# A change to a kernel

A Trainium2 kernel in raw Bass. Each change is traced through the code before it is run; then its result is given, and at the end why.

## The inputs

From the reference program:

~~~python
kernel_name = 'mk_perceiver_d1_seqx_r4_85c551'
~~~

The reference program's inputs, by name, type and shape:

~~~text
x: float32 [64, 32, 256]
ctx_1024: float32 [64, 257, 256]
L0_xattn_Wq: float32 [256, 256]
L0_xattn_bq: float32 [256]
L0_xattn_Wk: float32 [256, 256]
L0_xattn_bk: float32 [256]
L0_xattn_Wv: float32 [256, 256]
L0_xattn_bv: float32 [256]
L0_attn_Wq: float32 [256, 256]
L0_attn_bq: float32 [256]
L0_attn_Wk: float32 [256, 256]
L0_attn_bk: float32 [256]
L0_attn_Wv: float32 [256, 256]
L0_attn_bv: float32 [256]
L0_attn_Wo: float32 [256, 256]
L0_attn_bo: float32 [256]
L0_ffn_gate_W: float32 [256, 8]
L0_ffn_W1: float32 [8, 256, 512]
L0_ffn_b1: float32 [8, 512]
L0_ffn_W2: float32 [8, 512, 256]
L0_ffn_b2: float32 [8, 256]
~~~

## The kernel

This version passes the check below. Parts that the changes do not touch are left out, as marked.

~~~python
from contextlib import ExitStack
import numpy as np
import concourse.bass as bass
from concourse import mybir
ALU = mybir.AluOpType
ACT = mybir.ActivationFunctionType
AX = mybir.AxisListType
F32 = mybir.dt.float32
BF16 = mybir.dt.bfloat16
I32 = mybir.dt.int32
U32 = mybir.dt.uint32
P = 128
B, T, D = 64, 32, 256
S = 257
H, DH = 16, 16
E, HID = 8, 512
N = B * T
GB = P // T
G = N // P
DC = D // P
# ... lines 21 to 37 left out
C_IDENT = 0
C_ROPE = C_IDENT + P
# ... lines 40 to 49 left out
C_UP_TO = C_EARLIER + P
C_END = C_UP_TO + E * E
def shape_constants():
    c = np.zeros((P, C_END), np.float32)
    p = np.arange(P)
    c[:, C_IDENT:C_IDENT + P] = np.eye(P)
# ... lines 56 to 72 left out
    c[:, C_UP_TO:C_END] = np.tri(E).reshape(1, E * E)
# ... lines 74 to 79 left out
class Group:
    def __init__(self, i, c):
        self.i, self.c, self.p = i, c, c % 2
    def count(self, before=0):
        return self.i * 2 + (self.c + 1 - before)
    def visits(self):
        return self.i + (self.c // 2 + 1)
    def index(self):
        return self.i * 2 + self.c
# ... lines 89 to 91 left out
    def index(self):
        return self.i * LOOK + self.c
    def count(self, before=0):
        return self.i * LOOK + (self.c + 1 - before)
# ... lines 96 to 99 left out
    def pair_visits(self, before=0):
# ... lines 101 to 112 left out
def wait(engine, semaphore, value):
    if not (isinstance(value, int) and value <= 0):
        engine.wait_ge(semaphore, value)
def pipeline(engine, slot):
    def groups(i, u, known):
        return [Group(i, u - lag) if not known or 0 <= 2 * i + u - lag < G else None for lag in (0, 1, 2, 3, -1)]
# ... lines 119 to 124 left out
def group(n):
    return Group(n // 2, n % 2)
# ... lines 127 to 132 left out
def wait_apart(engine, semaphore, value, passed):
    wait(engine, semaphore, value)
    if not isinstance(value, int):
        engine.sem_inc(passed, 1)
def perceiver_layer(nc, x, ctx, consts, slots_init, xWq, xbq, xWk, xbk, xWvT, xbv, WqT, bq, WkT, bk, WvT, bv, WoT, bo,
# ... lines 138 to 140 left out
    with ExitStack() as stack:
# ... lines 142 to 150 left out
        cst = sb("cst", [P, C_END])
        ident = cst[:, C_IDENT:C_IDENT + P]
        rope = cst[:, C_ROPE:C_ROPE + T]
        k_rope = cst[:, C_KROPE:C_KROPE + HQ * T].rearrange("p (h t) -> p h t", h=HQ)
        k_ropes = sb("k_ropes", [P, HQ, GB, T])
        tokens = cst[:, C_TOKEN:C_TOKEN + G * TOP * 2].rearrange("p (g k c) -> p g k c", g=G, k=TOP)
        causal_low = sb("causal_low", [P, T], BF16)
        query_rows = sb("query_rows", [P, P], BF16)
        vhead_mask = cst[:, C_VHEAD:C_VHEAD + HQ]
# ... lines 160 to 168 left out
        w_xv = sb("w_xv", [P, DC, D])
        w_q = sb("w_q", [P, DC, D])
        w_k = sb("w_k", [P, DC, D])
        w_v = sb("w_v", [P, DC, D])
        w_o = sb("w_o", [P, DC, D])
        b_cols = sb("b_cols", [P, 3, DC])
        xbv_rows = sb("xbv_rows", [P, D])
        bo_rows = sb("bo_rows", [P, D])
# ... lines 177 to 198 left out
        mixT = sb("mixT", [P, DC, P])
# ... lines 200 to 230 left out
        ones = sb("ones", [P, P], BF16)
# ... lines 232 to 266 left out
        turn = [ps("turn0"), ps("turn1")]
        xa = [ps("xa0"), ps("xa1")]
        pair = ps("sa01", (P, 2, 512))
        sa = [pair[:, 0], pair[:, 1], ps("sa2")]
        att = pair[:, :, 0:D].rearrange("p r (h k) -> p r h k", k=T)
        gp = ps("gp")
        exp_bank = [sa[2], gp]
        def turn_bank(t):
            return turn[0] if isinstance(t.i, int) and t.index() < EARLY else turn[t.pair]
        def down_bank(t):
            return turn[1] if isinstance(t.i, int) and t.index() < EARLY else exp_bank[t.pair]
        consts_in, xw_in, xb_in, sw_in, rows_in = (sem(n) for n in ("consts_in", "xw_in", "xb_in", "sw_in", "rows_in"))
# ... lines 279 to 284 left out
        names = ("stats1 mv1 eps1 rstd1 xn1 xn1T_ps xn1T_ready x_bv_ready qbk0 qkT_ps qkT_ready "
                 "turned ctxT_ready scores smax_ready ebias_ready probs_ready recip1 probsT_ps probsT_ready "
                 "mix_ps mix_ready mixT_ps mixT_ready xv_ps x1_ready "
                 "stats2 mv2 eps2 rstd2 xn2_ready xn2T_ps xn2T_ready x1_bo_ready k_ps q_ps v_ps qT_ready bvo_ps bo_ready last_ps last_ready "
# ... lines 289 to 310 left out
            rows = choice_rows[k * N + q * GC * P:k * N + (q + 1) * GC * P]
            engine.dma_start(choices[:, k, q * GC:(q + 1) * GC], rows.rearrange("(g p) d -> p g d", p=P)).then_inc(choice_loaded[q], 16)
        @block.sync
        def _(sp):
            sp.dma_start(raw_wq[:], xWq.rearrange("(c p) d -> p c d", p=P)).then_inc(xw_in, 16)
            sp.dma_start(raw_wk[:], xWk.rearrange("(c p) d -> p c d", p=P)).then_inc(xw_in, 16)
            def load_x(g):
                sp.dma_start(x_in[:, g.p], x[bass.ds(g.index() * P, P)]).then_inc(x_loaded[g.p], 16)
            def load_context(g):
                src = ctx[bass.ds(g.index() * GB, GB)]
                sp.dma_start(ctx_in[:, g.p].rearrange("p b s d -> p b (s d)"),
                             src[:, 0:S - 1].rearrange("b (p s) d -> p b (s d)", s=SK)).then_inc(ctx_loaded[g.p], 16)
            def load_last_rows(g):
                src = ctx[bass.ds(g.index() * GB, GB)]
                sp.dma_start(ctx_last[:, g.p], src[:, S - 1:S].broadcast_to([GB, T, D])).then_inc(last_loaded[g.p], 16)
            def load(g):
                if not (isinstance(g.i, int) and g.index() < 2):
                    sp.wait_ge(s["x_bv_ready"], g.count(2))
# ... lines 329 to 353 stand in the diff
            sp.wait_ge(constants_set, 2)
            sp.dma_start(normed_rows[N:N + P], exp_scaled[:, 0]).then_inc(spare_stored, 16)
            def store(d):
                sp.wait_ge(s["xn3_ready"], d.count())
                sp.dma_start(normed_rows[bass.ds(d.index() * P, P)], xn3[:, d.p]).then_inc(rows_stored[d.p], 16)
            def load_expert(a):
                src, w, weights_in = (W1, w1, w1_in) if a.p == 0 else (W2, w2, w2_in)
                e = bass.ds(a.i + a.c // 2, 1)
                sp.dma_start(w[:, e].rearrange("p e c n -> p (e c) n"), src[e].rearrange("e (c p) n -> p (e c) n", p=P)).then_inc(weights_in, 16)
                if a.p == 1:
                    sp.dma_start(b2_rows[:, e].rearrange("p e n -> p (e n)"), b2[e].broadcast_to([P, D])).then_inc(exp_b_in, 16)
            def slot(a, b, d, c, f):
                following = a is not None and not (isinstance(a.i, int) and a.index() + 2 >= G)
                if following:
                    load(Group(a.i, a.c + 2))
                run((store, d))
                if following:
                    load_last_rows(Group(a.i, a.c + 2))
                run((load_expert, a))
            pipeline(sp, slot)
            def first_slot(t):
                return sp.value_load(table[0:1, 1, bass.ds(t.index(), 1)], min_val=0, max_val=SLOTS - P)
            def load_ids(t, first):
                sp.dma_start(ids[:, t.slot], slots[bass.ds(first, P)]).then_inc(ids_loaded[t.slot], 16)
            load_expert(group(15))
            sp.wait_ge(s["table_ready"], 1)
            for sm in scattered:
                sp.wait_ge(sm, 16 * TOP * EARLY_GROUPS // 2)
# ... lines 382 to 384 left out
            sp.wait_ge(s["table_ready"], 2)
            for sm in scattered:
                sp.wait_ge(sm, 16 * TOP * G // 2)
            with sp.Fori(0, (TABLE - LOOK) // LOOK) as i:
                for c in range(LOOK):
                    t = Tile(i, c)
                    sp.wait_ge(scattered_out[t.pair], t.pair_visits() * 16)
                    load_ids(t.ahead(LOOK), first_slot(t.ahead(LOOK)))
            for n in range(TILES, TABLE):
                sp.wait_ge(ids_loaded[n % LOOK], 16 * (TABLE // LOOK))
            for n in (TILES - 2, TILES - 1):
                sp.wait_ge(scattered_out[n % 2], Tile(0, n).pair_visits() * 16)
            for q in range(COMBINE):
                load_choice(sp, 0, q)
            for q in range(COMBINE):
                sp.wait_ge(s["combined"], q + 1)
                sp.dma_start(out[q * GC * P:(q + 1) * GC * P].rearrange("(g p) d -> p g d", p=P),
                             x3[:, q * GC:(q + 1) * GC]).then_inc(out_stored, 16)
            sp.wait_ge(out_stored, 16 * COMBINE)
        @block.gpsimd
        def _(pool):
            nc.gpsimd.memset(ones[:], 1.0).then_inc(ones_set, 1)
            nc.gpsimd.memset(eps[:], LN_EPS)
            nc.gpsimd.memset(power[:], -0.5).then_inc(constants_set, 1)
            pool.wait_ge(constants_set, 1)
            nc.gpsimd.memset(exp_scaled[:, 0], 0.0).then_inc(constants_set, 1)
            nc.gpsimd.memset(routed_before[:], 0.0)
            pool.wait_ge(consts_in, 16)
            nc.gpsimd.tensor_copy(earlier[:], cst[:, C_EARLIER:C_EARLIER + P]).then_inc(tri_ready, 1)
            nc.gpsimd.tensor_copy(causal_low[:], cst[:, C_CAUSAL:C_CAUSAL + T]).then_inc(tri_ready, 1)
            nc.gpsimd.tensor_copy(query_rows[:], cst[:, C_QUERY:C_QUERY + P]).then_inc(tri_ready, 1)
            def rstd_of(g, n):
                pool.wait_ge(s[f"mv{n}"], g.count())
                nc.gpsimd.tensor_tensor(var_eps[:, n - 1], mean_var[:, n - 1, 1:2], eps[:], ALU.add).then_inc(s[f"eps{n}"], 1)
                pool.wait_ge(s[f"eps{n}"], g.count())
                nc.gpsimd.tensor_tensor(rstd[:, n - 1], var_eps[:, n - 1], power[:], ALU.pow).then_inc(s[f"rstd{n}"], 1)
            def residual1(g):
# ... lines 422 to 428 stand in the diff
            def with_scores(b):
                pool.wait_ge(s["att_ps"], b.count())
            def residual2(a):
                if isinstance(a.i, int) and a.index() == 0:
                    pool.wait_ge(s["bo_ready"], 1)
                pool.wait_ge(s["x1_ready"], a.count())
                nc.gpsimd.tensor_tensor(x1_bo[:, a.p], x1[:, a.p], bo_rows[:], ALU.add).then_inc(s["x1_bo_ready"], 1)
            def residual3(d):
                pool.wait_ge(s["xn3_ready"], d.count())
                nc.gpsimd.tensor_tensor(x3[:, bass.ds(d.index(), 1)], x2[:, d.p].unsqueeze(1), xn3[:, d.p].unsqueeze(1), ALU.add).then_inc(s["x3_ready"], 1)
            def scatter(c):
                if isinstance(c.i, int) and c.index() == 0:
                    pool.wait_ge(slots_empty, 16)
                pool.wait_ge(s["row_ready"], c.count())
                wait_apart(pool, s["place_slot_ready"], c.count(), pool_passed)
                for k in range(TOP):
                    nc.gpsimd.indirect_dma_start(
# ... lines 446 to 457 left out
            def gather(t):
                is_early = isinstance(t.i, int) and t.index() < EARLY
                rows = normed_rows[0:EARLY_GROUPS * P] if is_early else normed_rows
                if isinstance(t.i, int) and t.index() in (0, EARLY):
# ... lines 462 to 465 left out
                if isinstance(t.i, int) and RING <= t.index() < EARLY + RING:
# ... lines 467 to 493 left out
        def _(act):
            act.wait_ge(fused, 1)
            nc.scalar.activation(wqk[:], xa[0][:].rearrange("p (c d) -> p c d", c=DC), ACT.Copy, scale=SCALE).then_inc(fused_copied, 1)
# ... lines 497 to 504 left out
            def turned(g, b):
                act.wait_ge(s["turned"], g.count(1) * GB + (b + 1))
                nc.scalar.copy(ctxT[:, g.p, b, :, 0:S - 1], turn[(b + 1) // 2 % 2][:].rearrange("p (c k) -> p c k", c=DC)).then_inc(s["ctxT_ready"], 1)
            def turned_last(g):
                if isinstance(g.i, int) and g.index() == 0:
                    act.wait_ge(s["last_ps"], 1)
                    nc.scalar.copy(last_keysT[:], gp[:, 0:DC * B].rearrange("p (c b) -> p c b", c=DC)).then_inc(s["last_ready"], 1)
# ... lines 512 to 514 left out
            turned(Group(0, 0), 0)
            turned(Group(0, 0), 1)
            turned_last(Group(0, 0))
            turned(Group(0, 0), 2)
            turned(Group(0, 0), 3)
            def flat(ap):
                return ap[:].rearrange("p c t -> p (c t)")
            def norm1T(a):
                copy_out(flat(xn1T), xa[0], D, "xn1T_ps", "xn1T_ready", a)
            def norm2T(b):
                copy_out(flat(xn2T), sa[0], D, "xn2T_ps", "xn2T_ready", b)
            def norm3T(c):
                copy_out(flat(xn3T), gp, D, "xn3T_ps", "xn3T_ready", c)
            def queries(a):
                if isinstance(a.i, int) and a.index() == 0:
                    act.wait_ge(bias_copied, 3)
                with_bias(qkT, xa[1], bqk, "qkT_ps", "qkT_ready", a)
            def values(b):
                act.wait_ge(s["v_ps"], b.count())
                for r in range(HQ):
                    rows = slice(r * T, (r + 1) * T)
                    last = nc.scalar.copy(v_heads[rows, :, :, r, 0:DH].rearrange("p b c w -> p (b c) w"),
                                          sa[1][rows, D:2 * D].rearrange("p (n w) -> p n w", w=DH))
                last.then_inc(s["v_heads_ready"], 1)
            def cross_exp(a):
                act.wait_ge(s["ebias_ready"], a.count())
                nc.scalar.activation(probs[:], xa[0][:, 0:S], ACT.Exp, bias=ebias[:],
                                     accum_out=ssum[:, 0:1]).then_inc(s["probs_ready"], 1)
            def cross_probsT(a):
                copy_out(flat(probsT), xa[1], D, "probsT_ps", "probsT_ready", a)
            def cross_mixT(a):
                copy_out(flat(mixT), xa[0], D, "mixT_ps", "mixT_ready", a)
            def gates_exp(c):
                act.wait_ge(s["logit_bias_ready"], c.count())
                nc.scalar.activation(gate_exp[:], gp[:, 3 * P:3 * P + E], ACT.Exp, bias=logit_bias[:],
# ... lines 550 to 553 left out
            def self_weightsT(d):
                copy_out(flat(attT), sa[2], 512, "attT_ps", "attT_ready", d)
            def self_yT(d):
                copy_out(flat(yT), sa[2], D, "yT_ps", "yT_ready", d)
# ... lines 558 to 570 left out
            def relu(t):
                if isinstance(t.i, int) and 2 <= t.index() < EARLY:
# ... lines 573 to 580 left out
            def current_w1(t):
                if isinstance(t.i, int) and t.index() == 0:
                    act.wait_ge(w1_in, E * 16)
                    act.wait_ge(s["table_ready"], 1)
                if isinstance(t.i, int) and t.index() == EARLY:
# ... lines 586 to 588 left out
                nc.scalar.copy(w1_now[:, t.pair].unsqueeze(1), w1[:, bass.ds(e, 1)]).then_inc(s["w1_ready"], 1)
            def expert_xT(t):
                if isinstance(t.i, int) and 2 <= t.index() <= EARLY + 1:
# ... lines 592 to 613 left out
        def _(dve):
            dve.wait_ge(consts_in, 16)
            nc.vector.memset(v_heads[:], 0.0).then_inc(s["v_heads_zero"], 1)
            dve.wait_ge(s["v_heads_zero"], 1)
            nc.vector.tensor_copy(v_heads[:, :, :, :, DH].rearrange("p b c h -> p (b c) h"),
                                  vhead_mask.unsqueeze(1).broadcast_to([P, GB * H // HQ, HQ])).then_inc(s["v_heads_zero"], 1)
            def norm(g, n, src):
                nc.vector.bn_stats(stats[:, n - 1], src).then_inc(s[f"stats{n}"], 1)
# ... lines 622 to 624 left out
            def normed(g, n, src, dst, done):
                dve.wait_ge(s[f"rstd{n}"], g.count())
                nc.vector.tensor_scalar(dst, src, mean_var[:, n - 1, 0:1], rstd[:, n - 1], ALU.subtract, ALU.mult).then_inc(s[done], 1)
# ... lines 628 to 632 left out
            def bias_score(g):
                dve.wait_ge(s["xn1"], g.count())
                nc.vector.tensor_tensor_reduce(out=xn1_bk[:], in0=xn1[:, g.p], in1=wqbk_rows[:], scale=1.0, scalar=0.0,
                                               op0=ALU.mult, op1=ALU.add, accum_out=qbk[:, g.p, 0:1]).then_inc(s["qbk0"], 1)
            def bias_score_end(g):
                dve.wait_ge(s["qbk0"], g.count())
                nc.vector.tensor_tensor(qbk[:, g.p, 1:2], qbk[:, g.p, 0:1], bqbk[:], ALU.add)
            norm1(Group(0, 0))
            mean_of(Group(0, 0), 1)
            normed1(Group(0, 0))
            nc.vector.tensor_copy(k_ropes[:], k_rope.unsqueeze(2).broadcast_to([P, HQ, GB, T])).then_inc(s["k_ropes_ready"], 1)
            dve.wait_ge(s["k_ropes_ready"], 1)
            dve.wait_ge(fused_bias, 1)
            for dst, at, n in ((wqbk_rows, 0, D), (bqbk, D, 1), (bqk, D + 2, DC)):
                nc.vector.tensor_scalar(dst[:], gp[:, at:at + n], SCALE, None, ALU.mult).then_inc(bias_copied, 1)
            dve.wait_ge(bias_copied, 3)
            bias_score(Group(0, 0))
            bias_score_end(Group(0, 0))
# ... lines 651 to 659 left out
            def largest_experts(c):
                wait_apart(dve, s["top_gates_ready"], c.count(), dve_passed)
                nc.vector.max_index(top_experts[:], top_gates[:], gates[:]).then_inc(s["top_index"], 1)
                nc.vector.tensor_scalar(top_sum[:, 0:1], top_gates[:, 0:1], top_gates[:, 1:2], 1e-8, ALU.add, ALU.add).then_inc(s["top_sum_ready"], 1)
# ... lines 664 to 668 left out
            def chosen_rows(c):
                dve.wait_ge(s["top_expert_ready"], c.count())
                for k in range(TOP):
                    nc.vector.tensor_scalar(chosen[:, k], cst[:, C_EXPERT:C_EXPERT + E], top_expert[:, k:k + 1], None,
                                            ALU.is_equal).then_inc(s["chosen_ready"], 1)
            def routed_rows(c):
                dve.wait_ge(s["chosen_ready"], c.count() * TOP)
                nc.vector.tensor_tensor(routed[:], chosen[:, 0], chosen[:, 1], ALU.add).then_inc(s["routed_ready"], 1)
            def slot_rows(c):
# ... lines 678 to 680 left out
                nc.vector.tensor_copy(slot_row[:, c.p, :, 0:3:2].unsqueeze(1), tokens[:, bass.ds(c.index(), 1)]).then_inc(s["row_ready"], 1)
            def routed_sum(c):
                dve.wait_ge(s["routed_ready"], c.count())
                nc.vector.tensor_tensor(routed_before[:, 1 - c.p], routed_before[:, c.p], routed[:], ALU.add).then_inc(s["routed_sum"], 1)
            def gate_places(c):
                dve.wait_ge(s["rank_ps"], c.count())
                if isinstance(c.i, int) and c.index() == EARLY_GROUPS - 1:
                    nc.vector.tensor_scalar(counts[:], gp[0:1, 3 * P + 2 * E:3 * P + 3 * E], 1.0 - P, None, ALU.add).then_inc(s["table_step"], 1)
                if isinstance(c.i, int) and c.index() == G - 1:
                    nc.vector.tensor_copy(counts[:], gp[0:1, 3 * P + 2 * E:3 * P + 3 * E]).then_inc(s["table_step"], 1)
                nc.vector.tensor_tensor(places[:], gp[:, 3 * P + E:3 * P + 2 * E], cst[:, C_FIRST:C_FIRST + E], ALU.add).then_inc(s["places_ready"], 1)
            def own_places(c):
                dve.wait_ge(s["places_ready"], c.count())
                if isinstance(c.i, int) and c.index() > 0:
                    dve.wait_ge(s["place_slot_ready"], c.count(1))
                for k in range(TOP):
                    nc.vector.tensor_tensor_reduce(out=own_place[:, k], in0=chosen[:, k], in1=places[:], scale=1.0, scalar=0.0,
                                                   op0=ALU.mult, op1=ALU.add, accum_out=place[:, k:k + 1]).then_inc(s["place_ready"], 1)
            def own_slots(c):
                dve.wait_ge(s["place_ready"], c.count() * TOP)
# ... lines 701 to 707 stand in the diff
                        out=qT[:, k].rearrange("p (b t) -> p b t", b=GB),
                        in0=sa[1][:, k * P:(k + 1) * P].rearrange("p (b t) -> p b t", b=GB),
                        scalar=b_cols[:, 0, k:k + 1], in1=rope.unsqueeze(1).broadcast_to([P, GB, T]), op0=ALU.add, op1=ALU.mult)
                last.then_inc(s["qT_ready"], 1)
            def keys_of(b, k):
                dve.wait_ge(s["k_ps"], b.count())
                nc.vector.scalar_tensor_tensor(
                    out=k_heads[:, k], in0=sa[0][:, D + k * P:D + (k + 1) * P].unsqueeze(1).broadcast_to([P, HQ, P]),
                    scalar=b_cols[:, 1, k:k + 1], in1=k_ropes[:].rearrange("p h b t -> p h (b t)"),
                    op0=ALU.add, op1=ALU.mult).then_inc(s["k_heads_ready"], 1)
            def cross_largest(a):
                dve.wait_ge(s["scores"], a.count())
                nc.vector.tensor_reduce(smax[:], xa[0][:, 0:S], AX.X, ALU.max, negate=True).then_inc(s["smax_ready"], 1)
            def cross_bias(a):
                dve.wait_ge(s["smax_ready"], a.count())
                nc.vector.tensor_scalar(ebias[:], smax[:], qbk[:, a.p, 1:2], qbk[:, a.p, 1:2], ALU.subtract, ALU.add).then_inc(s["ebias_ready"], 1)
            def self_largest(b):
                dve.wait_ge(s["att_ps"], b.count())
                nc.vector.tensor_reduce(att_max[:].rearrange("p (r h) -> p r h", r=2), att, AX.X, ALU.max).then_inc(s["att_max_ready"], 1)
            def less_largest(b):
                dve.wait_ge(s["att_max_ready"], b.count())
                nc.vector.tensor_tensor(att_sub[:].rearrange("p (r h) k -> p r h k", r=2), att,
                                        att_max[:].rearrange("p (r h) -> p r h", r=2).unsqueeze(3).broadcast_to([P, 2, H // 2, T]),
                                        ALU.subtract).then_inc(s["att_sub_ready"], 1)
            def logits_largest(c):
                dve.wait_ge(s["logits_ps"], c.count())
                nc.vector.tensor_reduce(logit_bias[:], gp[:, 3 * P:3 * P + E], AX.X, ALU.max, negate=True).then_inc(s["logit_bias_ready"], 1)
            def cross_sum(a):
                dve.wait_ge(s["probs_ready"], a.count())
                nc.vector.reciprocal(ssum[:, 1:2], ssum[:, 0:1]).then_inc(s["recip1"], 1)
            def cross_mix(a):
                dve.wait_ge(last_loaded[a.p], a.visits() * 16)
                dve.wait_ge(s["mix_ps"], a.count())
                nc.vector.scalar_tensor_tensor(out=mix[:], in0=ctx_last[:, a.p], scalar=probs[:, S - 1:S],
# ... lines 742 to 755 stand in the diff
            def self_sums(d):
                heads = sa[2][:, 0:H * (DH + 1)].rearrange("p (h w) -> p h w", w=DH + 1)
                dve.wait_ge(s["y_ps"], d.count())
                nc.vector.reciprocal(att_scale[:], heads[:, :, DH]).then_inc(s["att_scale_ready"], 1)
            def self_scaled(d):
                heads = sa[2][:, 0:H * (DH + 1)].rearrange("p (h w) -> p h w", w=DH + 1)
                dve.wait_ge(s["att_scale_ready"], d.count())
                nc.vector.tensor_tensor(as_heads(y[:], H, DH), heads[:, :, 0:DH],
                                        att_scale[:].unsqueeze(2).broadcast_to([P, H, DH]), ALU.mult).then_inc(s["y_ready"], 1)
            def self_end(d):
                if isinstance(d.i, int) and d.index() >= 2:
                    dve.wait_ge(s["x3_ready"], d.count(2))
                dve.wait_ge(s["x1_bo_ready"], d.count())
                dve.wait_ge(s["o_ps"], d.count())
                nc.vector.tensor_tensor(x2[:, d.p], sa[2][:, 0:D], x1_bo[:, d.p], ALU.add).then_inc(s["x2_ready"], 1)
            def norm3(d):
                dve.wait_ge(s["x2_ready"], d.count())
# ... lines 773 to 775 left out
            def normed3(d):
                if not (isinstance(d.i, int) and d.index() < 2):
# ... lines 778 to 797 left out
            tile_number = cst[0:1, C_TILE:C_TILE + LATE]
            def tiles_of_experts(done):
                dve.wait_ge(s["table_step"], done + 1)
                nc.vector.tensor_tensor(started[:], counts[:].unsqueeze(2).broadcast_to([1, E, N // P]),
                                        cst[0:1, C_FULL:C_FULL + N // P].unsqueeze(1).broadcast_to([1, E, N // P]),
                                        ALU.is_gt).then_inc(s["table_step"], 1)
                dve.wait_ge(s["table_step"], done + 2)
                nc.vector.tensor_reduce(tile_count[:], started[:], AX.X, ALU.add).then_inc(s["table_step"], 1)
                dve.wait_ge(s["table_step"], done + 3)
                nc.vector.tensor_tensor(up_to[:], tile_count[:].unsqueeze(1).broadcast_to([1, E, E]),
                                        cst[0:1, C_UP_TO:C_UP_TO + E * E].rearrange("p (a b) -> p a b", a=E), ALU.mult).then_inc(s["table_step"], 1)
                nc.vector.tensor_scalar(row_skip[:], tile_count[:], -float(P), float(N), ALU.mult, ALU.add).then_inc(s["table_step"], 1)
                dve.wait_ge(s["table_step"], done + 4)
                nc.vector.tensor_reduce(tile_end[:], up_to[:], AX.X, ALU.add).then_inc(s["table_step"], 1)
                dve.wait_ge(s["table_step"], done + 6)
                return done + 6
            def tiles_passed(done, n):
                nc.vector.tensor_tensor(passed[:, 0:n], tile_number[:, 0:n].unsqueeze(2).broadcast_to([1, n, E]),
                                        tile_end[:].unsqueeze(1).broadcast_to([1, n, E]), ALU.is_ge).then_inc(s["table_step"], 1)
                dve.wait_ge(s["table_step"], done + 1)
                nc.vector.tensor_tensor(passed_rows[:, 0:n], passed[:, 0:n], row_skip[:].unsqueeze(1).broadcast_to([1, n, E]),
                                        ALU.mult).then_inc(s["table_step"], 1)
                nc.vector.tensor_reduce(tile_expert[:, 0, 0:n], passed[:, 0:n], AX.X, ALU.add).then_inc(s["table_step"], 1)
                dve.wait_ge(s["table_step"], done + 2)
                nc.vector.tensor_reduce(tile_row[:, 0, 0:n], passed_rows[:, 0:n], AX.X, ALU.add).then_inc(s["table_step"], 1)
                dve.wait_ge(s["table_step"], done + 4)
                return done + 4
            def early_table():
                done = tiles_passed(tiles_of_experts(0), EARLY)
                nc.vector.tensor_scalar(table[:, 0, 0:EARLY], tile_expert[:, 0, 0:EARLY], float(E - 1), None, ALU.min)
                nc.vector.scalar_tensor_tensor(out=table[:, 1, 0:EARLY], in0=tile_number[:, 0:EARLY], scalar=float(P), in1=tile_row[:, 0, 0:EARLY],
                                               op0=ALU.mult, op1=ALU.add).then_inc(s["table_ready"], 1)
                nc.vector.tensor_scalar(early_count[:], tile_end[:], float(EARLY), None, ALU.min).then_inc(s["table_step"], 1)
                dve.wait_ge(s["table_step"], done + 1)
                nc.vector.tensor_scalar(early_gain[:], early_count[:], -1.0, early_count[:, E - 1:E], ALU.mult, ALU.add).then_inc(s["table_step"], 1)
                nc.vector.tensor_scalar(tile_start[:], tile_number, early_count[:, 0:1], float(P), ALU.add, ALU.mult).then_inc(s["table_step"], 1)
# ... lines 834 to 836 left out
            def late_table():
                done = tiles_of_experts(EARLY_STEPS)
                nc.vector.tensor_tensor(tile_end[:], tile_end[:], early_count[:], ALU.subtract).then_inc(s["table_step"], 1)
                nc.vector.scalar_tensor_tensor(out=row_skip[:], in0=early_gain[:], scalar=float(P), in1=row_skip[:],
                                               op0=ALU.mult, op1=ALU.add).then_inc(s["table_step"], 1)
# ... lines 842 to 844 left out
                nc.vector.tensor_tensor(table[:, 1, EARLY:TABLE], tile_start[:], tile_row[:, 0, 0:LATE], ALU.add).then_inc(s["table_ready"], 1)
            def expert_of(t):
                return dve.value_load(table[0:1, 0, bass.ds(t.index(), 1)], min_val=0, max_val=E - 1)
            def hidden(t):
                if isinstance(t.i, int) and t.index() == 0:
                    dve.wait_ge(exp_b_in, (E + HID // P) * 16)
                e = expert_of(t)
                if isinstance(t.i, int) and 2 <= t.index() <= EARLY:
                    dve.wait_ge(s["hid_ready"], t.count(2))
                dve.wait_ge(s["hid_ps"], t.count())
                nc.vector.tensor_tensor(hid[:, t.pair].unsqueeze(1), xa[t.pair][:].rearrange("p (e c n) -> p e c n", e=1, c=HID // P),
                                        b1_cols[:, bass.ds(e, 1)].unsqueeze(3).broadcast_to([P, 1, HID // P, P]), ALU.add).then_inc(s["hid_biased"], 1)
# ... lines 857 to 860 left out
            def expert_out(t):
                e = expert_of(t)
                dve.wait_ge(s["exp_ps"], t.count())
                nc.vector.tensor_tensor(exp_out[:, t.pair].unsqueeze(1), down_bank(t)[:, 0:D].unsqueeze(1), b2_rows[:, bass.ds(e, 1)], ALU.add).then_inc(s["exp_out_ready"], 1)
# ... lines 865 to 892 left out
                (largest_gates, group(15)), (largest_experts, group(15)), (weights_sum, group(15)), (chosen_rows, group(15)),
                (slot_rows, group(15)), (routed_rows, group(15)), (expert_out, early(4)), (gate_places, group(15)), (own_places, group(15)),
                (own_slots, group(15)), (hidden, early(7)), (last_table, group(15)), (expert_out, early(5)), (hidden, early(8)),
                (hidden, early(9)), (expert_out, early(6)), (hidden, early(10)), (expert_out, early(7)), (routed_sum, group(15)),
                (expert_out, early(8)), (expert_out, early(9)), (hidden, early(11)), (expert_out, early(10)), (expert_out, early(11)),
                (hidden, early(12)))
            tiles(dve, step)
            dve.wait_ge(s["x3_ready"], G)
            for q in range(COMBINE):
                part = slice(q * GC, (q + 1) * GC)
                dve.wait_ge(choice_loaded[q], 16 * TOP)
                nc.vector.tensor_tensor(choices[:, 0, part], choices[:, 0, part], choices[:, 1, part], ALU.add).then_inc(s["first_added"], 1)
                dve.wait_ge(s["first_added"], q + 1)
                nc.vector.tensor_tensor(x3[:, part], x3[:, part], choices[:, 0, part], ALU.add).then_inc(s["combined"], 1)
        @block.tensor
        def _(pe):
            mm = nc.tensor.matmul
            def transposes(bank, src, n=DC):
# ... lines 911 to 925 stand in the diff
                wait(pe, s["ctxT_ready"], g.count(1) * 5 + (0, 0, 2, 1)[b])
                for c in range(DC):
                    for k in range(SK):
                        last = nc.tensor.transpose(turn[(b + 1) // 2 % 2][:, (c * SK + k) * P:(c * SK + k + 1) * P],
                                                   ctx_in[:, g.p, b, k, c * P:(c + 1) * P], ident)
                last.then_inc(s["turned"], 1)
            pe.wait_ge(xb_in, 48)
            for k in range(DC):
                bk_all = raw_b[:, 1, k:k + 1].broadcast_to([P, P])
                mm(gp[:, 0:D], bk_all, raw_wq[:, k], start=(k == 0), stop=(k == DC - 1))
            for k in range(DC):
                bk_all = raw_b[:, 1, k:k + 1].broadcast_to([P, P])
                mm(gp[:, D:D + 1], bk_all, raw_b[:, 0, k:k + 1], start=(k == 0), stop=(k == DC - 1))
            for m in range(DC):
                for k in range(DC):
                    last = mm(gp[:, D + 2 + m:D + 3 + m], raw_wk[:, k, m * P:(m + 1) * P], raw_b[:, 0, k:k + 1],
                              start=(k == 0), stop=(k == DC - 1))
            last.then_inc(fused_bias, 1)
            for b in range(GB):
                turn_context(Group(0, 0), b)
            pe.wait_ge(bias_copied, 3)
            for c in range(DC):
                last = nc.tensor.transpose(gp[:, c * B:(c + 1) * B], last_keys[:, c * P:(c + 1) * P], ident[0:B, 0:B])
            last.then_inc(s["last_ps"], 1)
            pe.wait_ge(fused_copied, 1)
            def project(bank, at, w, src):
                for m in range(DC):
                    for k in range(DC):
                        last = mm(bank[:, at + m * P:at + (m + 1) * P], w[:, k, m * P:(m + 1) * P], src[:, k],
                                  start=(k == 0), stop=(k == DC - 1))
                return last
            def norm1T(a):
                pe.wait_ge(s["xn1"], a.count())
                transposes(xa[0], xn1[:, a.p]).then_inc(s["xn1T_ps"], 1)
            def norm2T(b):
                wait(pe, s["att_sub_ready"], b.count(1))
                pe.wait_ge(s["xn2_ready"], b.count())
                transposes(sa[0], xn2[:]).then_inc(s["xn2T_ps"], 1)
            def norm3T(c):
                wait(pe, s["places_ready"], c.count(1))
                pe.wait_ge(s["xn3_ready"], c.count())
                transposes(gp, xn3[:, c.p]).then_inc(s["xn3T_ps"], 1)
            def queries(a):
                wait(pe, s["x1_ready"], a.count(1))
                pe.wait_ge(s["xn1T_ready"], a.count())
# ... lines 971 to 977 stand in the diff
            def self_keys(b):
                pe.wait_ge(s["xn2T_ready"], b.count())
                project(sa[0], D, w_k, xn2T).then_inc(s["k_ps"], 1)
            def self_values(b):
                wait_apart(pe, s["att_sub_ready"], b.count(), pe_passed)
                for j in range(GB):
                    for k in range(DC):
                        for r in range(HQ):
                            own_heads = w_v[:, k].rearrange("p (c r w) -> p c r w", r=HQ, w=DH)[:, :, r]
                            last = mm(sa[1][T * r:T * r + T, D + j * HQ * DH:D + (j + 1) * HQ * DH], xn2T[:, k, T * j:T * j + T], own_heads,
                                      start=(k == 0), stop=(k == DC - 1), tile_position=(0, T * r))
                last.then_inc(s["v_ps"], 1)
            def logits_rows(c):
                if isinstance(c.i, int) and c.index() == 0:
                    pe.wait_ge(gate_in, 16)
                    pe.wait_ge(tri_ready, 1)
                pe.wait_ge(s["xn3T_ready"], c.count())
                for k in range(DC):
                    last = mm(gp[:, 3 * P:3 * P + E], xn3T[:, k], gate_w[:, k], start=(k == 0), stop=(k == DC - 1))
                last.then_inc(s["logits_ps"], 1)
            def ranks(c):
                wait(pe, s["routed_sum"], c.count(1))
                pe.wait_ge(s["routed_ready"], c.count())
                rank = gp[:, 3 * P + E:3 * P + 2 * E]
                mm(rank, earlier[:], routed[:], start=True, stop=False)
                last = mm(rank, ones[:], routed_before[:, c.p], start=False, stop=True)
                if isinstance(c.i, int) and c.index() in (EARLY_GROUPS - 1, G - 1):
                    so_far = gp[0:1, 3 * P + 2 * E:3 * P + 3 * E]
                    mm(so_far, ones[:, 0:1], routed[:], start=True, stop=False)
                    last = mm(so_far, ones[:, 0:1], routed_before[:, c.p], start=False, stop=True)
                last.then_inc(s["rank_ps"], 1)
            def cross_scores(a):
                pe.wait_ge(s["qkT_ready"], a.count())
                pe.wait_ge(s["ctxT_ready"], a.count() * 5)
                for k in range(DC):
                    for j in range(GB):
                        last = mm(xa[0][T * j:T * j + T, 0:S], qkT[:, k, T * j:T * j + T], ctxT[:, a.p, j, k],
                                  start=(k == 0), stop=(k == DC - 1), tile_position=(0, T * j))
                last.then_inc(s["scores"], 1)
            def cross_probsT(a):
                pe.wait_ge(s["probs_ready"], a.count())
                transposes(xa[1], probs[:], SK).then_inc(s["probsT_ps"], 1)
            def cross_mix(a):
                pe.wait_ge(s["probsT_ready"], a.count())
                for k in range(SK):
                    for j in range(GB):
                        last = mm(xa[0][T * j:T * j + T, 0:D], probsT[:, k, T * j:T * j + T], ctx_in[:, a.p, j, k],
                                  start=(k == 0), stop=(k == SK - 1), tile_position=(0, T * j))
                last.then_inc(s["mix_ps"], 1)
            def cross_mixT(a):
                pe.wait_ge(s["mix_ready"], a.count())
# ... lines 1029 to 1044 stand in the diff
                pe.wait_ge(s["qT_ready"], b.count())
                pe.wait_ge(s["k_heads_ready"], b.count() * DC)
                for r in range(2):
                    mm(sa[r][:, 0:D], query_rows[:], causal_low[:].unsqueeze(1).broadcast_to([P, H // 2, T]), start=True, stop=False)
                for k in range(DC):
                    for r in range(2):
                        rows = slice(r * HQ * DH, (r + 1) * HQ * DH)
                        for j in range(GB):
                            last = mm(sa[r][T * j:T * j + T, k * HQ * T:(k + 1) * HQ * T], qT[rows, k, T * j:T * j + T], k_heads[rows, k, :, T * j:T * j + T],
                                      start=False, stop=(k == DC - 1), tile_position=(r * HQ * DH, T * j))
                last.then_inc(s["att_ps"], 1)
            def self_weightsT(d):
                wait(pe, s["x2_ready"], d.count(1))
                pe.wait_ge(s["att_exp_ready"], d.count())
                transposes(sa[2], att_exp[:].rearrange("p h k -> p (h k)"), H // HQ).then_inc(s["attT_ps"], 1)
            def self_mix(d):
                pe.wait_ge(s["v_heads_ready"], d.count())
                pe.wait_ge(s["attT_ready"], d.count())
                w = HQ * (DH + 1)
                for n in range(H // HQ):
                    c4 = n // 2 + n % 2 * 2
                    for j in range(GB):
                        last = mm(sa[2][T * j:T * j + T, c4 * w:(c4 + 1) * w], attT[:, n, T * j:T * j + T],
                                  v_heads[:, j, c4].rearrange("p h w -> p (h w)"), start=True, stop=True, tile_position=(0, T * j))
                last.then_inc(s["y_ps"], 1)
            def self_yT(d):
                pe.wait_ge(s["y_ready"], d.count())
                transposes(sa[2], y[:]).then_inc(s["yT_ps"], 1)
            def self_out(d):
                pe.wait_ge(s["yT_ready"], d.count())
                for k in range(DC):
                    last = mm(sa[2][:, 0:D], yT[:, k], w_o[:, k], start=(k == 0), stop=(k == DC - 1))
# ... lines 1077 to 1092 left out
            def turn_rows(t):
                if isinstance(t.i, int) and 0 < t.index() <= EARLY:
# ... lines 1095 to 1097 left out
            def up_half(t, half):
                for m in range(half * 2, half * 2 + 2):
                    for k in range(DC):
                        last = mm(xa[t.pair][:, m * P:(m + 1) * P], w1_now[:, t.pair, k, m * P:(m + 1) * P], xgT[:, t.pair, k],
                                  start=(k == 0), stop=(k == DC - 1))
                return last
            def up_first(t):
                if t.index() < 2:
                    pe.wait_ge(s["mixT_ready"] if t.index() == 0 else s["x1_ready"], G)
# ... lines 1107 to 1118 left out
            def down_half(t, half):
                e = expert_of(t)
                for k in range(half * 2, half * 2 + 2):
                    last = mm(down_bank(t)[:, 0:D].unsqueeze(1), hid_relu[:, t.pair, k], w2[:, bass.ds(e, 1), k], start=(k == 0), stop=(k == HID // P - 1))
# ... lines 1123 to 1133 left out
            def step(t, following, after, ahead):
# ... lines 1135 to 1140 left out
                for k in range(HID // P):
                    last = mm(down_bank(t)[:, 0:D].unsqueeze(1), hid_relu[:, t.pair, k], w2[:, bass.ds(e, 1), k], start=(k == 0), stop=(k == HID // P - 1))
# ... lines 1143 to 1167 left out
def kernel(x, ctx_1024, L0_xattn_Wq, L0_xattn_bq, L0_xattn_Wk, L0_xattn_bk, L0_xattn_Wv, L0_xattn_bv,
# ... lines 1169 to 1172 left out
    arrays = {
        "x": np.asarray(x).reshape(N, D), "ctx": ctx_1024,
        "consts": shape_constants(), "slots_init": empty_slots(),
        "xWq": L0_xattn_Wq, "xbq": L0_xattn_bq, "xWk": L0_xattn_Wk, "xbk": L0_xattn_bk,
        "xWvT": np.asarray(L0_xattn_Wv).T, "xbv": L0_xattn_bv,
        "WqT": np.asarray(L0_attn_Wq).T, "bq": L0_attn_bq, "WkT": np.asarray(L0_attn_Wk).T, "bk": L0_attn_bk,
        "WvT": np.asarray(L0_attn_Wv).T, "bv": L0_attn_bv, "WoT": np.asarray(L0_attn_Wo).T, "bo": L0_attn_bo,
# ... lines 1180 to 1191 left out
~~~

## The check

Each version is built for the chip and then run in the instruction-level simulator with its race detector on. The run must end, and the outputs must be finite and agree with the reference within bounds. A version can fail by a data race, a semaphore race, a deadlock, NaN or inf, wrong values, a read of memory that it has not written, or a refusal by the build. The simulator fills memory that was never written with NaN and refuses most reads of bytes that still belong to an earlier tile. The race detector takes semaphore waits and drains, with what follows from them, as order. Queue order serves between TensorE's matmuls and transposes, except in the row-tile case below; on another engine it does not order a compute instruction's write after an earlier compute instruction's read, whatever the distance. It also counts as data races, when nothing orders them, two engines on one PSUM bank and 32-partition quadrant, reads included; two matmuls from different row tiles of one tiling mode into one bank and quadrant; and two Pool instructions in which different Q7 cores both read or both write the same 16 partitions, the cores being counted from each operand's start partition. A wait on an engine's compute instruction covers its earlier compute instructions. Most reads of SBUF or PSUM bytes last written under another tensor's name are refused, padding included.

## Change 1, to the kernel above

~~~diff
--- before.py
+++ after.py
@@ -329,25 +329,31 @@
                     sp.wait_ge(s["mix_ready"], g.count(2))
                 load_x(g)
                 load_context(g)
+            sp.dma_start(ident, consts[:, C_IDENT:C_IDENT + P]).then_inc(xw_in, 16)
+            load_x(Group(0, 0))
+            load_context(Group(0, 0))
             with nc.allow_non_contiguous_dma(reason="bias columns"):
                 sp.dma_start(raw_b[:, 0], xbq.rearrange("(c p) -> p c", p=P)).then_inc(xb_in, 16)
                 sp.dma_start(raw_b[:, 1], xbk.rearrange("(c p) -> p c", p=P)).then_inc(xb_in, 16)
-            load_x(Group(0, 0))
             sp.dma_start(last_keys[:], ctx[:, S - 1]).then_inc(xb_in, 16)
-            sp.dma_start(cst[:], consts).then_inc(consts_in, 16)
-            load_context(Group(0, 0))
-            for w, src in ((w_xv, xWvT), (w_q, WqT), (w_k, WkT), (w_v, WvT), (w_o, WoT)):
+            sp.dma_start(cst[:, C_IDENT + P:C_END], consts[:, C_IDENT + P:C_END]).then_inc(consts_in, 16)
+            load_last_rows(Group(0, 0))
+            def load_weights(w, src):
                 sp.dma_start(w[:], src.rearrange("(c p) d -> p c d", p=P)).then_inc(sw_in, 16)
+            sp.dma_start(w_xv[:], xWvT.rearrange("(c p) d -> p c d", p=P)).then_inc(rows_in, 16)
+            load_x(Group(0, 1))
+            load_context(Group(0, 1))
+            sp.dma_start(xbv_rows[:], xbv.unsqueeze(0).broadcast_to([P, D])).then_inc(rows_in, 16)
+            sp.dma_start(bo_rows[:], bo.unsqueeze(0).broadcast_to([P, D])).then_inc(rows_in, 16)
+            for w, src in ((w_k, WkT), (w_q, WqT), (w_v, WvT)):
+                load_weights(w, src)
             with nc.allow_non_contiguous_dma(reason="bias columns"):
                 for j, src in enumerate((bq, bk, bv)):
                     sp.dma_start(b_cols[:, j], src.rearrange("(c p) -> p c", p=P)).then_inc(sw_in, 16)
-            sp.dma_start(xbv_rows[:], xbv.unsqueeze(0).broadcast_to([P, D])).then_inc(rows_in, 16)
-            sp.dma_start(bo_rows[:], bo.unsqueeze(0).broadcast_to([P, D])).then_inc(rows_in, 16)
+            load_weights(w_o, WoT)
             sp.dma_start(gate_w[:], gate_W.rearrange("(c p) e -> p c e", p=P)).then_inc(gate_in, 16)
             sp.dma_start(slots.rearrange("(a b) c -> a (b c)", a=P), slots_init.rearrange("(a b) c -> a (b c)", a=P)).then_inc(slots_empty, 16)
-            load(Group(0, 1))
-            for c in range(2):
-                load_last_rows(Group(0, c))
+            load_last_rows(Group(0, 1))
             with nc.allow_non_contiguous_dma(reason="bias columns"):
                 for m in range(HID // P):
                     sp.dma_start(b1_cols[:, :, m], b1[:, m * P:(m + 1) * P].rearrange("e p -> p e")).then_inc(exp_b_in, 16)
@@ -422,7 +428,7 @@
                 pool.wait_ge(x_loaded[g.p], g.visits() * 16)
                 nc.gpsimd.tensor_tensor(x_bv[:, g.p], x_in[:, g.p], xbv_rows[:], ALU.add).then_inc(s["x_bv_ready"], 1)
             rstd_of(Group(0, 0), 1)
-            pool.wait_ge(rows_in, 32)
+            pool.wait_ge(rows_in, 48)
             residual1(Group(0, 0))
             def with_keys(b):
                 pool.wait_ge(s["k_ps"], b.count())
@@ -701,7 +707,7 @@
                 nc.vector.tensor_copy(place_slot[:, c.p], place[:]).then_inc(s["place_slot_ready"], 1)
             def queries_of(b):
                 if isinstance(b.i, int) and b.index() == 0:
-                    dve.wait_ge(sw_in, 16 * 8)
+                    dve.wait_ge(sw_in, 16 * 7)
                 dve.wait_ge(s["q_ps"], b.count())
                 for k in range(DC):
                     last = nc.vector.scalar_tensor_tensor(
@@ -742,14 +748,14 @@
                                                in1=xa[0][:, 0:D], op0=ALU.mult, op1=ALU.add).then_inc(s["mix_ready"], 1)
             def cross_end(a):
                 dve.wait_ge(s["recip1"], a.count())
-                if isinstance(a.i, int) and a.index() == 0:
-                    dve.wait_ge(s["bvo_ps"], 1)
-                    dve.wait_ge(rows_in, 32)
-                    nc.vector.tensor_tensor(bo_rows[:], gp[:, 0:D], bo_rows[:], ALU.add).then_inc(s["bo_ready"], 1)
                 dve.wait_ge(s["x_bv_ready"], a.count())
                 dve.wait_ge(s["xv_ps"], a.count())
                 nc.vector.scalar_tensor_tensor(out=x1[:, a.p], in0=xa[1][:, 0:D], scalar=ssum[:, 1:2], in1=x_bv[:, a.p],
                                                op0=ALU.mult, op1=ALU.add).then_inc(s["x1_ready"], 1)
+                if isinstance(a.i, int) and a.index() == 0:
+                    dve.wait_ge(s["bvo_ps"], 1)
+                    dve.wait_ge(rows_in, 48)
+                    nc.vector.tensor_tensor(bo_rows[:], gp[:, 0:D], bo_rows[:], ALU.add).then_inc(s["bo_ready"], 1)
             def norm2(a):
                 dve.wait_ge(s["x1_ready"], a.count())
                 norm(a, 2, x1[:, a.p])
@@ -911,15 +917,17 @@
                 for c in range(n):
                     last = nc.tensor.transpose(bank[:, c * P:(c + 1) * P], src[:, c * P:(c + 1) * P], ident)
                 return last
+            def keep_busy(n):
+                for _ in range(n):
+                    mm(sa[2][:, 0:P], ones[:], ones[:], start=True, stop=True)
             pe.wait_ge(ones_set, 1)
-            for _ in range(25):
-                mm(turn[1][:, 0:P], ones[:], ones[:], start=True, stop=True)
-            pe.wait_ge(xw_in, 32)
+            keep_busy(32)
+            pe.wait_ge(xw_in, 48)
             for m in range(DC):
                 for k in range(DC):
                     last = mm(xa[0][:, m * D:(m + 1) * D], raw_wq[:, k, m * P:(m + 1) * P], raw_wk[:, k], start=(k == 0), stop=(k == DC - 1))
             last.then_inc(fused, 1)
-            pe.wait_ge(consts_in, 16)
+            keep_busy(8)
             def turn_context(g, b):
                 if b == 0:
                     pe.wait_ge(ctx_loaded[g.p], g.visits() * 16)
@@ -971,7 +979,7 @@
                 project(xa[1], 0, wqk, xn1T).then_inc(s["qkT_ps"], 1)
             def self_queries(b):
                 if isinstance(b.i, int) and b.index() == 0:
-                    pe.wait_ge(sw_in, 16 * 8)
+                    pe.wait_ge(sw_in, 16 * 7)
                 wait(pe, s["v_heads_ready"], b.count(1))
                 pe.wait_ge(s["xn2T_ready"], b.count())
                 project(sa[1], 0, w_q, xn2T).then_inc(s["q_ps"], 1)
@@ -1029,16 +1037,18 @@
                 transposes(xa[0], mix[:]).then_inc(s["mixT_ps"], 1)
             def cross_out(a):
                 if isinstance(a.i, int) and a.index() == 0:
-                    pe.wait_ge(sw_in, 16 * 8)
+                    pe.wait_ge(rows_in, 48)
+                pe.wait_ge(s["mixT_ready"], a.count())
+                for k in range(DC):
+                    last = mm(xa[1][:, 0:D], mixT[:, k], w_xv[:, k], start=(k == 0), stop=(k == DC - 1))
+                last.then_inc(s["xv_ps"], 1)
+                if isinstance(a.i, int) and a.index() == 0:
+                    pe.wait_ge(sw_in, 16 * 7)
                     pe.wait_ge(bias_copied, 3)
                     pe.wait_ge(s["last_ready"], 1)
                     for k in range(DC):
                         last = mm(gp[:, 0:D], b_cols[:, 2, k:k + 1].broadcast_to([P, P]), w_o[:, k], start=(k == 0), stop=(k == DC - 1))
                     last.then_inc(s["bvo_ps"], 1)
-                pe.wait_ge(s["mixT_ready"], a.count())
-                for k in range(DC):
-                    last = mm(xa[1][:, 0:D], mixT[:, k], w_xv[:, k], start=(k == 0), stop=(k == DC - 1))
-                last.then_inc(s["xv_ps"], 1)
             def self_scores(b):
                 if isinstance(b.i, int) and b.index() == 0:
                     pe.wait_ge(tri_ready, 3)
~~~

### Trace

1. Hunks in order.
   - SP: `ident` gets its own DMA on `xw_in`, and `cst` loses those columns. x, context and last-row loads move, `w_xv` moves to `rows_in`, and the weights are reordered.
   - Pool: `rows_in` wait 32 to 48.
   - DVE `queries_of`: `sw_in` 16*8 to 16*7.
   - DVE `cross_end`: the `bo_rows` block moves after the x1 instruction, and its `rows_in` wait becomes 48.
   - PE prologue: `keep_busy` on `sa[2]` instead of `turn[1]`, 32 then 8 matmuls; `xw_in` 48; `consts_in` wait removed.
   - PE `self_queries`: `sw_in` 16*7.
   - PE `cross_out`: `rows_in` 48 first, the xv matmuls, then the bvo matmuls on `gp`.

2. Semaphore totals.
   - `xw_in`: raw_wq, raw_wk and ident give 48; PE waits 48.
   - `xb_in`: xbq, xbk and last_keys still give 48.
   - `rows_in`: w_xv, xbv_rows and bo_rows give 48; Pool, DVE and PE each wait 48.
   - `sw_in`: w_k, w_q, w_v, three bias columns and w_o give 7*16 = 112; every printed wait is 16*7.
   Each wait takes the full sum, so none can be met by a mix of partial increments. The Trainium skill's DMA page warns that two DMAs on one semaphore can fill an intermediate count; no printed wait uses one. Waits in left-out lines cannot be checked.

3. Are all bytes of `cst` still loaded? The first DMA writes columns 0 to 127 (`C_IDENT = 0`, P = 128). The second writes `C_IDENT + P:C_END`, starting at `C_ROPE`. There is no gap and no overlap. Both write under the name `cst`, and `ident` is a view of it. Shapes are [128, 128] on both sides with the last dimension contiguous.

4. Who reads `ident`, now that `consts_in` no longer covers it? The readers are PE transposes: `turn_context`, the last_keys transpose with `ident[0:B, 0:B]`, and `transposes`. All stand after `pe.wait_ge(xw_in, 48)`, which includes ident's 16. Pool and DVE read the C_EARLIER, C_CAUSAL, C_QUERY, rope, vhead and token columns after their own `consts_in` waits. No printed line on those engines touches columns 0 to 127.

5. Did PE rely on the removed `consts_in` wait for anything else? PE operands `earlier`, `query_rows` and `causal_low` are Pool copies guarded by `tri_ready` (1 in `logits_rows`, 3 in `self_scores`), and Pool waited on `consts_in` before those copies. `ones` is guarded by `ones_set`. Nothing is left uncovered.

6. Reordered loads. `load_x(Group(0, 1))` and `load_context(Group(0, 1))` replace `load(Group(0, 1))`. That call's x_bv wait is skipped for index < 2, so it reduced to the same two loads. A first-use slot 1 needs no earlier release. Buffers x_in[:, 1] and ctx_in[:, 1] have had no earlier reader. `load_last_rows` runs once for c=0 and once for c=1, on separate `last_loaded[p]`, so `a.visits() * 16` = 16 for each first visit still fits. SP has no printed wait among these, so the queue cannot stall there.

7. `keep_busy` writes sa[2][:, 0:128]. Does another engine touch that bank then? `sa[2]` is read only by `self_sums`, `self_end`, the attT and yT copies and, through `exp_bank[0]`, late tiles. Each is after a PE increment that follows the prologue on the PE queue. Later PE writes there use start=True or transposes, on the same engine; the warm-up uses all rows, a single row tile. Operands are ones × ones in BF16 with 128 columns, inside one bank. The 8 in the middle touch neither xa[0], which ACT reads after `fused`, nor the turn banks.
   turn[1] without warm-up: b=1 writes (c*SK+k)*P blocks before the ACT copy, which `turned` gates, so the copy reads no unwritten bytes given that SK blocks fill the copied width; that copy is unchanged.

8. Prologue progress by hand. turn_context b=0 and b=1 for group 0 wait on nothing beyond the context load. b=2 waits `ctxT_ready` 2 and b=3 waits 1. ACT copies b=0 and b=1 first, so 2 is reached. ACT then sits in `turned_last` on `last_ps`. PE reaches that transpose after b=3 and `bias_copied` 3. DVE gives those after normed1 (x load, Pool rstd1) and `fused_bias`, which PE signalled before turning. No cycle appears. Pool computes rstd1 before its `rows_in` 48 wait, and that wait rests on DMAs alone.

9. `cross_out(0)` on PE. `rows_in` 48 covers `w_xv`, the only weight the xv matmuls read. `mixT_ready` orders mixT. Is xa[1] free? Its last reader before is ACT's probsT copy, and PE passed `probsT_ready` in `cross_mix`. Then `sw_in` 112 covers b_cols and w_o for bvo. The bank `gp` had readers DVE (bias copies) and ACT (`last_keysT`); `bias_copied` 3 and `last_ready` 1 still stand before the write.
   Later weights: w_q, w_k and w_v are read by self_* stages. PE passes `sw_in` 112 in `cross_out(0)`, and in `self_queries(0)` again. DVE's b_cols reads follow `k_ps`, or their own 16*7 wait.

10. `cross_end(0)` on DVE. x1 needs recip1, x_bv_ready and xv_ps. Then DVE waits `bvo_ps`. PE issues bvo right after xv, waiting only on DMAs and signals DVE and ACT already gave or give independently. So DVE's new stall point cannot hold PE in a cycle.

11. Does moving the `bo_rows` instruction behind x1 lose coverage? Formerly a wait on x1_ready 1 also covered the `bo_rows` read of gp and write. Users of bo_rows: `residual2` on Pool waits `bo_ready` 1 explicitly for index 0; later groups follow in Pool. The next PE write of gp is `norm3T(0)`, with places count(1) = 0 skipped, after `xn3_ready` 1. That DVE instruction comes after the moved one on the DVE queue, so the wait covers it. Moreover xn3 follows x2, which needs `x1_bo_ready` and so `bo_ready`. No printed PE write of gp falls between bvo and norm3T. ACT's reads of gp (xn3T copy, gates) follow later PE signals. bo_rows is updated in place elementwise, with its load guarded by `rows_in` 48; its in0 is the single PSUM operand and in1 is in SBUF, which is legal on VectorE.

12. Does PE rely on x1_ready 1 anywhere to cover gp? `queries(1)` waits count(1) = 1 and writes xa[1], whose reader is the x1 instruction itself. That is covered, and gp is not involved. At the late `up_first`, x1_ready G is much later than the moved block.

13. Weighing. The riskiest new access is DVE's late read of gp in the moved `bo_rows` addition against PE's `norm3T(0)`; `pe.wait_ge(s["xn3_ready"], c.count())` closes it. Next comes PE's read of `ident` without `consts_in`, closed by `pe.wait_ge(xw_in, 48)`. Counts agree on every printed wait. The remaining risk is an old `sw_in`, `rows_in` or `xw_in` count in an unprinted line. The forecast is that the version passes.

Verdict before the run: it passes the check (chance of passing: 91 in 100).

### Result

The version passed the check.

## Why change 1 passed

A near version failed with a data race:

~~~text
RaceCondition: Single-core race (core 0)
READ(w_o) without proper synchronization with prior op WRITE(w_o) that updates sw_in to 112, but this READ only waited on sw_in >= 0. The prior op is SDMA packets on HWDGE queue of SP (qSPDynamicHW) engines 0,1,2,3,4,5,6,7,8,9,10,11,12,13,14,15 (#21 on engine 0).
Prior Instruction I-73 :  SP DMACopy out=[dt.float32@w_o_set:[[512, 128], [256, 2], [1, 256]]] in=[dt.float32@in_WoT_set:[[256, 128], [32768, 2], [1, 256]]] queue=qSPDynamicHW mode=Copy oob_is_err=True cce_op=AluOpType.bypass single_packet=False ant_dge_precooked=True  update:S[sw_in]+=16
[cut]
~~~

From that version to this one:

~~~diff
--- before.py
+++ after.py
@@ -749,12 +749,12 @@
             def cross_end(a):
                 dve.wait_ge(s["recip1"], a.count())
+                dve.wait_ge(s["x_bv_ready"], a.count())
+                dve.wait_ge(s["xv_ps"], a.count())
+                nc.vector.scalar_tensor_tensor(out=x1[:, a.p], in0=xa[1][:, 0:D], scalar=ssum[:, 1:2], in1=x_bv[:, a.p],
+                                               op0=ALU.mult, op1=ALU.add).then_inc(s["x1_ready"], 1)
                 if isinstance(a.i, int) and a.index() == 0:
                     dve.wait_ge(s["bvo_ps"], 1)
                     dve.wait_ge(rows_in, 48)
                     nc.vector.tensor_tensor(bo_rows[:], gp[:, 0:D], bo_rows[:], ALU.add).then_inc(s["bo_ready"], 1)
-                dve.wait_ge(s["x_bv_ready"], a.count())
-                dve.wait_ge(s["xv_ps"], a.count())
-                nc.vector.scalar_tensor_tensor(out=x1[:, a.p], in0=xa[1][:, 0:D], scalar=ssum[:, 1:2], in1=x_bv[:, a.p],
-                                               op0=ALU.mult, op1=ALU.add).then_inc(s["x1_ready"], 1)
             def norm2(a):
                 dve.wait_ge(s["x1_ready"], a.count())
@@ -1039,4 +1039,10 @@
                 if isinstance(a.i, int) and a.index() == 0:
                     pe.wait_ge(rows_in, 48)
+                pe.wait_ge(s["mixT_ready"], a.count())
+                for k in range(DC):
+                    last = mm(xa[1][:, 0:D], mixT[:, k], w_xv[:, k], start=(k == 0), stop=(k == DC - 1))
+                last.then_inc(s["xv_ps"], 1)
+                if isinstance(a.i, int) and a.index() == 0:
+                    pe.wait_ge(sw_in, 16 * 7)
                     pe.wait_ge(bias_copied, 3)
                     pe.wait_ge(s["last_ready"], 1)
@@ -1044,8 +1050,4 @@
                         last = mm(gp[:, 0:D], b_cols[:, 2, k:k + 1].broadcast_to([P, P]), w_o[:, k], start=(k == 0), stop=(k == DC - 1))
                     last.then_inc(s["bvo_ps"], 1)
-                pe.wait_ge(s["mixT_ready"], a.count())
-                for k in range(DC):
-                    last = mm(xa[1][:, 0:D], mixT[:, k], w_xv[:, k], start=(k == 0), stop=(k == DC - 1))
-                last.then_inc(s["xv_ps"], 1)
             def self_scores(b):
                 if isinstance(b.i, int) and b.index() == 0:
~~~

The easiest place to break was the first read of `w_o` on PE, in the `bvo_ps` matmuls of `cross_out`. This change splits the weights: `w_xv` moves to `rows_in`, while `w_o` and `b_cols` stay on `sw_in`, now seven transfers, 112 in all. Of the load waits, the xv matmuls need only `pe.wait_ge(rows_in, 48)`. The bvo matmuls read `w_o[:, k]` and `b_cols[:, 2, k:k + 1]`, and `pe.wait_ge(sw_in, 16 * 7)` now stands before them, ahead of the `bias_copied` and `last_ready` waits.

The near version had `pe.wait_ge(rows_in, 48)`, then `bias_copied` and `last_ready`, and then the bvo matmuls. None of those waits covers SP's loads on `sw_in`. The message says so: the write of `w_o` "updates sw_in to 112", and the read "only waited on sw_in >= 0". The reader is cut from the message; it is likely this matmul, since the other printed reader of `w_o`, `self_out`, follows `self_queries`, which carries its own `sw_in` wait.

The message points to the rule, and the Trainium skill's DMA page agrees: landed data is known by the full completion count, for `w_o` here 112 on `sw_in`. Moving xv ahead of bvo, and x1 ahead of the `bo_rows` addition, keeps the new wait behind the xv matmuls and x1 from waiting on `bvo_ps`.

On a chip. No chip run of this version is shown, and a pass in the simulator leaves that open.

The trace in hindsight. Step 9 decided it: "Then `sw_in` 112 covers b_cols and w_o for bvo", with step 2 giving the recount of seven transfers, 7 * 16 = 112. Step 7 is false in one point: it says `sa[2]` is read "only by" the stages it lists, but `self_scaled` on DVE reads it too, through `heads[:, :, 0:DH]`. That read comes after `self_sums` and its `y_ps` wait, so the step's conclusion stands. Step 13 ranked the `gp` read and `ident` above `w_o`, though the near run broke at `w_o`. Step 2 rested on left-out lines for other waits on its counts; the pass settles that for the checker. The late `gp` read of steps 11 and 12 also raised no race.

To carry over. When loads are redistributed over semaphores, list for each first reader every operand it takes and the semaphore that now counts that operand's load. Check that a full-count wait on each stands before the read, on that engine or on an engine whose later signal it waits for.
